# A change to a kernel

A Trainium2 kernel in Tile. Each change is traced through the code before it is run; then its result is given, and at the end why.

## The inputs

From the reference program:

~~~python
kernel_name = 'mk_decoder_preln_d1_seqx_r2_f0b5b6'
~~~

The reference program's inputs, by name, type and shape:

~~~text
x: float32 [2, 2048, 512]
ctx_1024: float32 [2, 77, 512]
L0_attn_W_q: float32 [512, 512]
L0_attn_W_k: float32 [512, 512]
L0_attn_W_v: float32 [512, 512]
L0_attn_W_o: float32 [512, 512]
L0_ffn_weights: float32 [512, 512]
L0_ffn_scale: float32 [512]
L0_ffn_bias: float32 [512]
~~~

## The kernel

This version passes the check below.

~~~python
import math
from contextlib import ExitStack
import concourse.bass as bass
import concourse.tile as tile
from concourse import mybir
from concourse.masks import make_identity
from concourse._compat import with_exitstack
F32 = mybir.dt.float32
AF = mybir.ActivationFunctionType
ALU = mybir.AluOpType
AX = mybir.AxisListType
P = 128
B, S, D = 2, 2048, 512
H, DK = 16, 32
C = 77
ND = D // P
BLK = 512
NB = S // BLK
CPB = BLK // P
NCH = S // P
SCALE = 1.0 / math.sqrt(DK)
EPS = 1e-5
MAX_VAL = 100.0
GELU_C = math.sqrt(2.0 / math.pi)
@with_exitstack
def decoder_layer(
    ctx: ExitStack,
    tc: tile.TileContext,
    x: bass.AP,
    ctx_kv: bass.AP,
    ctx_t: bass.AP,
    wq_t: bass.AP,
    wk_t: bass.AP,
    wv_t: bass.AP,
    wo_t: bass.AP,
    wf_t: bass.AP,
    f_scale: bass.AP,
    f_bias: bass.AP,
    rope_cos: bass.AP,
    rope_sin: bass.AP,
    out: bass.AP,
):
    nc = tc.nc
    const = ctx.enter_context(tc.tile_pool(name="const", bufs=1))
    kvq = ctx.enter_context(tc.tile_pool(name="kvq", bufs=1))
    xpool = ctx.enter_context(tc.tile_pool(name="xpool", bufs=2))
    espool = ctx.enter_context(tc.tile_pool(name="es", bufs=4))
    work = ctx.enter_context(tc.tile_pool(name="work", bufs=6))
    small = ctx.enter_context(tc.tile_pool(name="small", bufs=2))
    ps_sc = ctx.enter_context(tc.tile_pool(name="ps_sc", bufs=2, space=bass.MemoryType.PSUM))
    ps_acc = ctx.enter_context(tc.tile_pool(name="ps_acc", bufs=1, space=bass.MemoryType.PSUM))
    ps_m = ctx.enter_context(tc.tile_pool(name="ps_m", bufs=2, space=bass.MemoryType.PSUM))
    def load_x(b, blk):
        t = xpool.tile([P, CPB, D], F32, tag="x", name=f"x_{b}_{blk}")
        nc.sync.dma_start(
            t, x[b, blk * BLK : (blk + 1) * BLK, :].rearrange("(c p) d -> p c d", p=P)
        )
        return t
    def load_w(src, name):
        t = const.tile([P, ND, D], F32, tag=name, name=name)
        nc.sync.dma_start(t, src.rearrange("(i p) o -> p i o", p=P))
        return t
    x_first = load_x(0, 0)
    wq = load_w(wq_t, "wq")
    wk = load_w(wk_t, "wk")
    wv = load_w(wv_t, "wv")
    cos = const.tile([P, NCH, DK], F32, tag="cos", name="cos")
    sin = const.tile([P, NCH, DK], F32, tag="sin", name="sin")
    nc.sync.dma_start(cos, rope_cos.rearrange("(c p) d -> p c d", p=P))
    nc.sync.dma_start(sin, rope_sin.rearrange("(c p) d -> p c d", p=P))
    ident = const.tile([P, P], F32, tag="ident", name="ident")
    make_identity(nc, ident)
    ones = const.tile([P, P], F32, tag="ones", name="ones")
    nc.vector.memset(ones, 1.0)
    eps = const.tile([P, 1], F32, tag="eps", name="eps")
    nc.vector.memset(eps, EPS)
    negpads = []
    for i in range(2):
        t = const.tile([P, CPB, P], F32, tag=f"negpad{i}", name=f"negpad{i}")
        nc.gpsimd.memset(t, 0.0)
        negpads.append(t)
    late = {}
    def late_loads():
        late["wo"] = load_w(wo_t, "wo")
        wf = load_w(wf_t, "wf")
        nc.vector.tensor_scalar(wf, wf, 0.0, 2.0, ALU.is_ge, ALU.mult)
        nc.vector.tensor_scalar_add(wf, wf, -1.0)
        late["wf"] = wf
        for name, src in (("fs", f_scale), ("fb", f_bias)):
            t = const.tile([P, D], F32, tag=name, name=name)
            nc.sync.dma_start(t, src.to_broadcast([P, D]))
            late[name] = t
        for b in range(B):
            t = const.tile([C, D], F32, tag=f"ctx{b}", name=f"ctx{b}")
            nc.sync.dma_start(t, ctx_kv[b])
            tt = const.tile([P, ND, C], F32, tag=f"ctxT{b}", name=f"ctxT{b}")
            nc.sync.dma_start(tt, ctx_t[b].rearrange("(i p) c -> p i c", p=P))
            late["ctx", b] = t, tt
    def chunk_stats(xb, c, mv):
        st = small.tile([P, 6], F32, tag="st", name="st", bufs=4)
        nc.vector.bn_stats(st, xb[:, c, :])
        nc.vector.bn_aggr(mv[:, c, :], st)
    def block_rstd(mv):
        rstd = small.tile([P, CPB], F32, tag="rstd", name="rstd")
        nc.scalar.activation(rstd, mv[:, :, 1], AF.Sqrt, bias=eps)
        nc.vector.reciprocal(rstd, rstd)
        return rstd
    def normed_transposed(xb, c, mv, rstd, dst):
        xn = work.tile([P, D], F32, tag="w", name="xn")
        nc.vector.tensor_scalar(
            xn, xb[:, c, :], mv[:, c, 0:1], rstd[:, c : c + 1], ALU.subtract, ALU.mult
        )
        pt = ps_m.tile([P, ND, P], F32, tag="m", name="pt")
        for i in range(ND):
            nc.tensor.transpose(pt[:, i, :], xn[:, i * P : (i + 1) * P], ident)
        nc.scalar.copy(dst, pt)
    def project_batch(b, first):
        q_t, k_t, v_n = [], [], []
        held = None
        def transpose_qk(blk, c, qk):
            pt = ps_sc.tile([P, 2, ND, P], F32, tag="sc", name="ptqk")
            flat = qk.rearrange("p a d -> p (a d)")
            for a in range(2):
                for i in range(ND):
                    j = a * ND + i
                    nc.tensor.transpose(pt[:, a, i, :], flat[:, j * P : (j + 1) * P], ident)
            cols = slice(c * P, (c + 1) * P)
            nc.scalar.copy(q_t[blk][:, :, cols], pt[:, 0])
            nc.vector.tensor_copy(k_t[blk][:, :, cols], pt[:, 1])
        for blk in range(NB):
            xb = first if blk == 0 else nxt
            if blk + 1 < NB:
                nxt = load_x(b, blk + 1)
            q_t.append(kvq.tile([P, ND, BLK], F32, tag=f"q{blk}", name=f"q_{b}_{blk}"))
            k_t.append(kvq.tile([P, ND, BLK], F32, tag=f"k{blk}", name=f"k_{b}_{blk}"))
            mv = small.tile([P, CPB, 2], F32, tag="mv", name="mv")
            for c in range(CPB):
                chunk_stats(xb, c, mv)
            rstd = block_rstd(mv)
            for c in range(CPB):
                ch = blk * CPB + c
                xnt = work.tile([P, ND, P], F32, tag="w", name="xnt")
                normed_transposed(xb, c, mv, rstd, xnt)
                pqk = ps_sc.tile([P, 2, D], F32, tag="sc", name="pqk")
                for a, w in enumerate((wq, wk)):
                    for i in range(ND):
                        nc.tensor.matmul(
                            pqk[:, a, :], xnt[:, i, :], w[:, i, :], start=(i == 0), stop=(i == ND - 1)
                        )
                pv = ps_m.tile([P, D], F32, tag="m", name="pv")
                for i in range(ND):
                    nc.tensor.matmul(pv, xnt[:, i, :], wv[:, i, :], start=(i == 0), stop=(i == ND - 1))
                v = kvq.tile([P, D], F32, tag=f"v{ch}", name=f"v_{b}_{ch}")
                nc.scalar.copy(v, pv)
                v_n.append(v)
                heads = pqk.rearrange("p a (h d) -> p (a h) d", d=DK)
                pairs = pqk.rearrange("p a (h i t) -> p (a h) i t", i=DK // 2, t=2)
                t1 = espool.tile([P, 2, D], F32, tag="es", name="t1")
                t2 = espool.tile([P, 2, D], F32, tag="es", name="t2")
                t2p = t2.rearrange("p a (h i t) -> p (a h) i t", i=DK // 2, t=2)
                sinp = sin[:, ch, :].rearrange("p (i t) -> p i t", t=2)
                nc.vector.tensor_tensor(
                    t1.rearrange("p a (h d) -> p (a h) d", d=DK),
                    heads,
                    cos[:, ch, None, :].to_broadcast([P, 2 * H, DK]),
                    ALU.mult,
                )
                for t in range(2):
                    nc.vector.tensor_tensor(
                        t2p[:, :, :, t],
                        pairs[:, :, :, 1 - t],
                        sinp[:, None, :, t].to_broadcast([P, 2 * H, DK // 2]),
                        ALU.mult,
                    )
                nc.gpsimd.tensor_add(t1, t1, t2)
                if held is not None:
                    transpose_qk(*held)
                held = (blk, c, t1)
                background(1)
        transpose_qk(*held)
        return q_t, k_t, v_n
    def after_attention(b, blk, ot):
        wo, wf, fs, fb = late["wo"], late["wf"], late["fs"], late["fb"]
        ctxn, ctxt = late["ctx", b]
        xb = load_x(b, blk)
        yield
        mv = small.tile([P, CPB, 2], F32, tag="mv", name="mv2")
        for c in range(CPB):
            cols = slice(c * P, (c + 1) * P)
            po = ps_m.tile([P, D], F32, tag="m", name="po")
            for i in range(ND):
                nc.tensor.matmul(po, ot[:, i, cols], wo[:, i, :], start=(i == 0), stop=(i == ND - 1))
            nc.vector.tensor_add(xb[:, c, :], po, xb[:, c, :])
            chunk_stats(xb, c, mv)
            yield
        rstd = block_rstd(mv)
        yield
        for c in range(CPB):
            normed_transposed(xb, c, mv, rstd, ot[:, :, c * P : (c + 1) * P])
            yield
        ph = ps_m.tile([C, BLK], F32, tag="m", name="ph")
        for i in range(ND):
            nc.tensor.matmul(ph, ctxt[:, i, :], ot[:, i, :], start=(i == 0), stop=(i == ND - 1))
        h = work.tile([C, BLK], F32, tag="w", name="h")
        nc.vector.tensor_copy(h, ph)
        u = work.tile([C, BLK], F32, tag="w", name="u")
        nc.gpsimd.tensor_mul(u, h, h)
        nc.gpsimd.tensor_scalar(u, u, 0.044715, 1.0, ALU.mult, ALU.add)
        nc.gpsimd.tensor_mul(u, u, h)
        nc.scalar.activation(u, u, AF.Tanh, scale=GELU_C)
        nc.vector.tensor_scalar(u, u, 1.0, 0.5, ALU.add, ALU.mult)
        nc.gpsimd.tensor_mul(u, u, h)
        yield
        yield
        mv = small.tile([P, CPB, 2], F32, tag="mv", name="mv3")
        for c in range(CPB):
            px = ps_m.tile([P, D], F32, tag="m", name="px")
            nc.tensor.matmul(px, u[:, c * P : (c + 1) * P], ctxn, start=True, stop=True)
            nc.vector.tensor_add(xb[:, c, :], px, xb[:, c, :])
            chunk_stats(xb, c, mv)
            yield
        rstd = block_rstd(mv)
        yield
        for c in range(CPB):
            normed_transposed(xb, c, mv, rstd, ot[:, :, c * P : (c + 1) * P])
            yield
        for c in range(CPB):
            pf = ps_m.tile([P, D], F32, tag="m", name="pf")
            for i in range(ND):
                nc.tensor.matmul(
                    pf, ot[:, i, c * P : (c + 1) * P], wf[:, i, :], start=(i == 0), stop=(i == ND - 1)
                )
            y = work.tile([P, D], F32, tag="w", name="y")
            nc.vector.tensor_mul(y, pf, fs)
            nc.gpsimd.tensor_add(y, y, fb)
            nc.vector.tensor_scalar(y, y, -MAX_VAL, MAX_VAL, ALU.max, ALU.min)
            nc.gpsimd.tensor_add(xb[:, c, :], xb[:, c, :], y)
            r0 = blk * BLK + c * P
            nc.sync.dma_start(out[b, r0 : r0 + P, :], xb[:, c, :])
            yield
    queue = []
    def background(n):
        while queue and n > 0:
            if next(queue[0], queue) is queue:
                queue.pop(0)
            else:
                n -= 1
    def drain():
        while queue:
            background(1)
    def attend_batch(b, q_t, k_t, v_n):
        blocks = [(qb, g) for qb in range(NB) for g in range(ND)]
        state = {}
        def pass1_half(n, u, hp):
            qb, g = blocks[n]
            c, kb = divmod(u, NB)
            mx = state["mx", n]
            ps = ps_sc.tile([P, 2, BLK], F32, tag="sc", name="ps1")
            for j in range(2):
                r = slice((2 * hp + j) * DK, (2 * hp + j + 1) * DK)
                nc.tensor.matmul(
                    ps[:, j, :],
                    q_t[qb][r, g, c * P : (c + 1) * P],
                    k_t[kb][r, g, :],
                    start=True,
                    stop=True,
                )
            nc.vector.tensor_reduce(mx[:, c, 2 * hp : 2 * hp + 2, kb], ps, AX.X, ALU.max)
        def pass1_begin(n):
            state["mx", n] = small.tile([P, CPB, 4, NB], F32, tag="mx", name="mx")
        def pass1_end(n):
            mx = state.pop(("mx", n))
            pad = negpads[n % 2]
            nc.vector.tensor_reduce(
                pad.rearrange("p c (h z) -> p c h z", z=DK)[:, :, :, 0], mx, AX.X, ALU.max, negate=True
            )
            pt = ps_m.tile([P, CPB, P], F32, tag="m", name="ptm")
            for c in range(CPB):
                nc.tensor.transpose(pt[:, c, :], pad[:, c, :], ident)
            neg = small.tile([P, BLK], F32, tag="neg", name="neg")
            nc.vector.tensor_copy(neg, pt.rearrange("p c q -> p (c q)"))
            state["neg", n] = neg
        def pass2_half(n, kc, hp):
            qb, g = blocks[n]
            neg = state["neg", n]
            kb, c = divmod(kc, CPB)
            ps = ps_sc.tile([P, 2, BLK], F32, tag="sc", name="ps2")
            for j in range(2):
                r = slice((2 * hp + j) * DK, (2 * hp + j + 1) * DK)
                nc.tensor.matmul(
                    ps[:, j, :],
                    k_t[kb][r, g, c * P : (c + 1) * P],
                    q_t[qb][r, g, :],
                    start=True,
                    stop=False,
                )
            for j in range(2):
                r0 = (2 * hp + j) * DK
                nc.tensor.matmul(
                    ps[:, j, :], ones[r0 : r0 + 1, :], neg[r0 : r0 + 1, :], start=False, stop=True
                )
            es = espool.tile([P, 2, BLK], F32, tag="es", name="es")
            nc.scalar.activation(es, ps, AF.Exp, scale=SCALE)
            return es
        def weigh(n, kc, pair):
            qb, g = blocks[n]
            if kc == 0:
                state["acc"] = (
                    ps_acc.tile([P, BLK], F32, tag="num", name="num"),
                    ps_acc.tile([P, BLK], F32, tag="den", name="den"),
                )
            num, den = state["acc"]
            for dst, lhs in ((num, v_n[kc]), (den, None)):
                for h in range(4):
                    r = slice(h * DK, (h + 1) * DK)
                    w = ones[:, 0:DK] if lhs is None else lhs[:, g * P + h * DK : g * P + (h + 1) * DK]
                    nc.tensor.matmul(
                        dst[r, :], w, pair[h // 2][:, h % 2, :], start=(kc == 0), stop=(kc == NCH - 1)
                    )
            if kc == NCH - 1:
                finish(n, num, den)
        def finish(n, num, den):
            qb, g = blocks[n]
            nsb = work.tile([P, BLK], F32, tag="w", name="nsb")
            nc.scalar.copy(nsb, num)
            dsb = work.tile([P, BLK], F32, tag="w", name="dsb")
            nc.vector.tensor_copy(dsb, den)
            def piece(i):
                cols = slice(i * P, (i + 1) * P)
                nc.vector.reciprocal(dsb[:, cols], dsb[:, cols])
                nc.gpsimd.tensor_mul(q_t[qb][:, g, cols], nsb[:, cols], dsb[:, cols])
                if i == CPB - 1 and g == ND - 1:
                    queue.append(after_attention(b, qb, q_t[qb]))
            pieces.extend((piece, i) for i in range(CPB))
        pieces = []
        pending = None
        steps = [(n, kc) for n in range(len(blocks)) for kc in range(NCH)]
        pass1_begin(0)
        for u in range(NCH):
            pass1_half(0, u, 0)
            pass1_half(0, u, 1)
            background(1)
        pass1_end(0)
        early = NCH - 2
        for n, kc in steps:
            ahead = []
            if n + 1 < len(blocks):
                if kc == 0:
                    pass1_begin(n + 1)
                if kc < early:
                    ahead = [
                        (u, hp)
                        for u in range(kc * NCH // early, (kc + 1) * NCH // early)
                        for hp in range(2)
                    ]
                elif kc == early:
                    pass1_end(n + 1)
            half = len(ahead) // 2
            for u, hp in ahead[:half]:
                pass1_half(n + 1, u, hp)
            first = pass2_half(n, kc, 0)
            if pending is not None:
                weigh(*pending)
            for u, hp in ahead[half:]:
                pass1_half(n + 1, u, hp)
            pair = (first, pass2_half(n, kc, 1))
            pending = (n, kc, pair)
            if pieces:
                f, i = pieces.pop(0)
                f(i)
            elif kc % 2 == 0:
                background(1)
        weigh(*pending)
        while pieces:
            f, i = pieces.pop(0)
            f(i)
    for b in range(B):
        qkv = project_batch(b, x_first if b == 0 else x_next)
        if b == 0:
            late_loads()
        drain()
        attend_batch(b, *qkv)
        if b + 1 < B:
            x_next = load_x(b + 1, 0)
    drain()
def kernel(**inputs):
    import numpy as _np
    import concourse.bacc as _bacc
    import concourse.tile as _tile
    from concourse import mybir as _mybir
    from concourse.bass_utils import run_bass_kernel_spmd as _run
    f32 = _np.float32
    inv_freq = f32(1.0) / _np.power(f32(10000.0), _np.arange(0, DK, 2, dtype=f32) / f32(DK))
    angle = _np.arange(S, dtype=f32)[:, None] * inv_freq.astype(f32)
    sin = _np.sin(angle)
    def flipped(name):
        a = _np.asarray(inputs[name])
        return _np.swapaxes(a, -1, -2)
    given = {
        "x": inputs["x"],
        "ctx": inputs["ctx_1024"],
        "ctx_t": flipped("ctx_1024"),
        "wq_t": flipped("L0_attn_W_q"),
        "wk_t": flipped("L0_attn_W_k"),
        "wv_t": flipped("L0_attn_W_v"),
        "wo_t": flipped("L0_attn_W_o"),
        "wf_t": flipped("L0_ffn_weights"),
        "f_scale": _np.asarray(inputs["L0_ffn_scale"]).reshape(1, D),
        "f_bias": _np.asarray(inputs["L0_ffn_bias"]).reshape(1, D),
        "rope_cos": _np.repeat(_np.cos(angle), 2, axis=1),
        "rope_sin": _np.stack([-sin, sin], axis=-1).reshape(S, DK),
    }
    nc = _bacc.Bacc("TRN2", target_bir_lowering=False, num_devices=1)
    arrays, args = {}, []
    for name, a in given.items():
        a = _np.ascontiguousarray(a)
        arrays[f"in_{name}_dram"] = a
        args.append(
            nc.dram_tensor(f"in_{name}_dram", a.shape, _mybir.dt.from_np(a.dtype), kind="ExternalInput").ap()
        )
    args.append(nc.dram_tensor("out_0_dram", (B, S, D), F32, kind="ExternalOutput").ap())
    with _tile.TileContext(nc) as tc:
        decoder_layer(tc, *args)
    r = _run(nc, [arrays], core_ids=[0])
    return r.results[0]["out_0_dram"]
~~~

## The check

Each version is built for the chip and then run in the instruction-level simulator with its race detector on. The run must end, and the outputs must be finite and agree with the reference within bounds. A version can fail by a data race, a semaphore race, a deadlock, NaN or inf, wrong values, a read of memory that it has not written, or a refusal by the build. The simulator fills memory that was never written with NaN and refuses most reads of bytes that still belong to an earlier tile. Tile gives a tile its slot at its first write; tiles of one tag take their slots in the order in which the code first writes them, while other ready work may be reordered; a deadlock over slots is found when the kernel is built. The race detector takes semaphore waits and drains, with what follows from them, as order. Queue order serves between TensorE's matmuls and transposes, except in the row-tile case below; on another engine it does not order a compute instruction's write after an earlier compute instruction's read, whatever the distance. It also counts as data races, when nothing orders them, two engines on one PSUM bank and 32-partition quadrant, reads included; two matmuls from different row tiles of one tiling mode into one bank and quadrant; and two Pool instructions in which different Q7 cores both read or both write the same 16 partitions, the cores being counted from each operand's start partition. A wait on an engine's compute instruction covers its earlier compute instructions. Most reads of SBUF or PSUM bytes last written under another tensor's name are refused, padding included.

## Change 1, to the kernel above

~~~diff
--- before.py
+++ after.py
@@ -43,42 +43,33 @@
     nc = tc.nc
     const = ctx.enter_context(tc.tile_pool(name="const", bufs=1))
     kvq = ctx.enter_context(tc.tile_pool(name="kvq", bufs=1))
-    xpool = ctx.enter_context(tc.tile_pool(name="xpool", bufs=2))
-    espool = ctx.enter_context(tc.tile_pool(name="es", bufs=4))
-    work = ctx.enter_context(tc.tile_pool(name="work", bufs=6))
+    xpool = ctx.enter_context(tc.tile_pool(name="xpool", bufs=6))
+    spool = ctx.enter_context(tc.tile_pool(name="spool", bufs=5))
+    work = ctx.enter_context(tc.tile_pool(name="work", bufs=4))
     small = ctx.enter_context(tc.tile_pool(name="small", bufs=2))
-    ps_sc = ctx.enter_context(tc.tile_pool(name="ps_sc", bufs=2, space=bass.MemoryType.PSUM))
-    ps_acc = ctx.enter_context(tc.tile_pool(name="ps_acc", bufs=1, space=bass.MemoryType.PSUM))
-    ps_m = ctx.enter_context(tc.tile_pool(name="ps_m", bufs=2, space=bass.MemoryType.PSUM))
-    def load_x(b, blk):
-        t = xpool.tile([P, CPB, D], F32, tag="x", name=f"x_{b}_{blk}")
-        nc.sync.dma_start(
-            t, x[b, blk * BLK : (blk + 1) * BLK, :].rearrange("(c p) d -> p c d", p=P)
-        )
+    ps_s = ctx.enter_context(tc.tile_pool(name="ps_s", bufs=3, space=bass.MemoryType.PSUM))
+    ps_acc = ctx.enter_context(tc.tile_pool(name="ps_acc", bufs=2, space=bass.MemoryType.PSUM))
+    ps_m = ctx.enter_context(tc.tile_pool(name="ps_m", bufs=3, space=bass.MemoryType.PSUM))
+    def load_x(b, ch):
+        t = xpool.tile([P, D], F32, tag="x", name=f"x_{b}_{ch}")
+        nc.sync.dma_start(t, x[b, ch * P : (ch + 1) * P, :])
         return t
     def load_w(src, name):
         t = const.tile([P, ND, D], F32, tag=name, name=name)
         nc.sync.dma_start(t, src.rearrange("(i p) o -> p i o", p=P))
         return t
-    x_first = load_x(0, 0)
+    x_next = [load_x(0, 0), load_x(0, 1)]
     wq = load_w(wq_t, "wq")
     wk = load_w(wk_t, "wk")
     wv = load_w(wv_t, "wv")
-    cos = const.tile([P, NCH, DK], F32, tag="cos", name="cos")
-    sin = const.tile([P, NCH, DK], F32, tag="sin", name="sin")
+    cos = const.tile([P, NCH, DK // 2], F32, tag="cos", name="cos")
+    sin = const.tile([P, NCH, DK // 2], F32, tag="sin", name="sin")
     nc.sync.dma_start(cos, rope_cos.rearrange("(c p) d -> p c d", p=P))
     nc.sync.dma_start(sin, rope_sin.rearrange("(c p) d -> p c d", p=P))
     ident = const.tile([P, P], F32, tag="ident", name="ident")
     make_identity(nc, ident)
-    ones = const.tile([P, P], F32, tag="ones", name="ones")
-    nc.vector.memset(ones, 1.0)
     eps = const.tile([P, 1], F32, tag="eps", name="eps")
     nc.vector.memset(eps, EPS)
-    negpads = []
-    for i in range(2):
-        t = const.tile([P, CPB, P], F32, tag=f"negpad{i}", name=f"negpad{i}")
-        nc.gpsimd.memset(t, 0.0)
-        negpads.append(t)
     late = {}
     def late_loads():
         late["wo"] = load_w(wo_t, "wo")
@@ -90,113 +81,101 @@
             t = const.tile([P, D], F32, tag=name, name=name)
             nc.sync.dma_start(t, src.to_broadcast([P, D]))
             late[name] = t
-        for b in range(B):
-            t = const.tile([C, D], F32, tag=f"ctx{b}", name=f"ctx{b}")
-            nc.sync.dma_start(t, ctx_kv[b])
-            tt = const.tile([P, ND, C], F32, tag=f"ctxT{b}", name=f"ctxT{b}")
-            nc.sync.dma_start(tt, ctx_t[b].rearrange("(i p) c -> p i c", p=P))
-            late["ctx", b] = t, tt
-    def chunk_stats(xb, c, mv):
-        st = small.tile([P, 6], F32, tag="st", name="st", bufs=4)
-        nc.vector.bn_stats(st, xb[:, c, :])
-        nc.vector.bn_aggr(mv[:, c, :], st)
-    def block_rstd(mv):
-        rstd = small.tile([P, CPB], F32, tag="rstd", name="rstd")
-        nc.scalar.activation(rstd, mv[:, :, 1], AF.Sqrt, bias=eps)
+    def load_ctx(b):
+        t = const.tile([C, D], F32, tag="ctx", name=f"ctx_{b}")
+        nc.sync.dma_start(t, ctx_kv[b])
+        tt = const.tile([P, ND, C], F32, tag="ctxT", name=f"ctxT_{b}")
+        nc.sync.dma_start(tt, ctx_t[b].rearrange("(i p) c -> p i c", p=P))
+        late["ctx"] = t, tt
+    def chunk_stats(xc, mv):
+        st = small.tile([P, 6], F32, tag="st", name="st")
+        nc.vector.bn_stats(st, xc)
+        nc.vector.bn_aggr(mv, st)
+    def rstd_of(var, n):
+        rstd = small.tile([P, n], F32, tag=f"rstd{n}", name="rstd")
+        nc.scalar.activation(rstd, var, AF.Sqrt, bias=eps)
         nc.vector.reciprocal(rstd, rstd)
         return rstd
-    def normed_transposed(xb, c, mv, rstd, dst):
+    def normed_transposed(xc, mean, rstd, dst):
         xn = work.tile([P, D], F32, tag="w", name="xn")
-        nc.vector.tensor_scalar(
-            xn, xb[:, c, :], mv[:, c, 0:1], rstd[:, c : c + 1], ALU.subtract, ALU.mult
-        )
+        nc.vector.tensor_scalar(xn, xc, mean, rstd, ALU.subtract, ALU.mult)
         pt = ps_m.tile([P, ND, P], F32, tag="m", name="pt")
         for i in range(ND):
             nc.tensor.transpose(pt[:, i, :], xn[:, i * P : (i + 1) * P], ident)
         nc.scalar.copy(dst, pt)
-    def project_batch(b, first):
+    def project_batch(b, ahead):
         q_t, k_t, v_n = [], [], []
         held = None
-        def transpose_qk(blk, c, qk):
-            pt = ps_sc.tile([P, 2, ND, P], F32, tag="sc", name="ptqk")
-            flat = qk.rearrange("p a d -> p (a d)")
-            for a in range(2):
+        def transpose_qk(ch, qk):
+            blk, c = divmod(ch, CPB)
+            cols = slice(c * P, (c + 1) * P)
+            for a, (t, copy) in enumerate(((q_t, nc.scalar.copy), (k_t, nc.vector.tensor_copy))):
+                pt = ps_m.tile([P, ND, P], F32, tag="m", name="ptqk")
                 for i in range(ND):
-                    j = a * ND + i
-                    nc.tensor.transpose(pt[:, a, i, :], flat[:, j * P : (j + 1) * P], ident)
-            cols = slice(c * P, (c + 1) * P)
-            nc.scalar.copy(q_t[blk][:, :, cols], pt[:, 0])
-            nc.vector.tensor_copy(k_t[blk][:, :, cols], pt[:, 1])
-        for blk in range(NB):
-            xb = first if blk == 0 else nxt
-            if blk + 1 < NB:
-                nxt = load_x(b, blk + 1)
-            q_t.append(kvq.tile([P, ND, BLK], F32, tag=f"q{blk}", name=f"q_{b}_{blk}"))
-            k_t.append(kvq.tile([P, ND, BLK], F32, tag=f"k{blk}", name=f"k_{b}_{blk}"))
-            mv = small.tile([P, CPB, 2], F32, tag="mv", name="mv")
-            for c in range(CPB):
-                chunk_stats(xb, c, mv)
-            rstd = block_rstd(mv)
-            for c in range(CPB):
-                ch = blk * CPB + c
-                xnt = work.tile([P, ND, P], F32, tag="w", name="xnt")
-                normed_transposed(xb, c, mv, rstd, xnt)
-                pqk = ps_sc.tile([P, 2, D], F32, tag="sc", name="pqk")
-                for a, w in enumerate((wq, wk)):
-                    for i in range(ND):
-                        nc.tensor.matmul(
-                            pqk[:, a, :], xnt[:, i, :], w[:, i, :], start=(i == 0), stop=(i == ND - 1)
-                        )
-                pv = ps_m.tile([P, D], F32, tag="m", name="pv")
+                    nc.tensor.transpose(pt[:, i, :], qk[:, a, i * P : (i + 1) * P], ident)
+                copy(t[blk][:, :, cols], pt)
+        for ch in range(NCH):
+            if ch == (NB - 1) * CPB:
+                drain()
+            xc = ahead.pop(0)
+            if ch + 2 < NCH:
+                ahead.append(load_x(b, ch + 2))
+            blk, c = divmod(ch, CPB)
+            if c == 0:
+                q_t.append(kvq.tile([P, ND, BLK], F32, tag=f"q{blk}", name=f"q_{b}_{blk}"))
+                k_t.append(kvq.tile([P, ND, BLK], F32, tag=f"k{blk}", name=f"k_{b}_{blk}"))
+            mv = small.tile([P, 2], F32, tag="mv1", name="mv")
+            chunk_stats(xc, mv)
+            rstd = rstd_of(mv[:, 1:2], 1)
+            xnt = work.tile([P, ND, P], F32, tag="w", name="xnt")
+            normed_transposed(xc, mv[:, 0:1], rstd, xnt)
+            pq = ps_s.tile([P, D], F32, tag="s", name="pq")
+            pk = ps_s.tile([P, D], F32, tag="s", name="pk")
+            pv = ps_s.tile([P, D], F32, tag="s", name="pv")
+            for dst, w in ((pq, wq), (pk, wk), (pv, wv)):
                 for i in range(ND):
-                    nc.tensor.matmul(pv, xnt[:, i, :], wv[:, i, :], start=(i == 0), stop=(i == ND - 1))
-                v = kvq.tile([P, D], F32, tag=f"v{ch}", name=f"v_{b}_{ch}")
-                nc.scalar.copy(v, pv)
-                v_n.append(v)
-                heads = pqk.rearrange("p a (h d) -> p (a h) d", d=DK)
-                pairs = pqk.rearrange("p a (h i t) -> p (a h) i t", i=DK // 2, t=2)
-                t1 = espool.tile([P, 2, D], F32, tag="es", name="t1")
-                t2 = espool.tile([P, 2, D], F32, tag="es", name="t2")
-                t2p = t2.rearrange("p a (h i t) -> p (a h) i t", i=DK // 2, t=2)
-                sinp = sin[:, ch, :].rearrange("p (i t) -> p i t", t=2)
-                nc.vector.tensor_tensor(
-                    t1.rearrange("p a (h d) -> p (a h) d", d=DK),
-                    heads,
-                    cos[:, ch, None, :].to_broadcast([P, 2 * H, DK]),
-                    ALU.mult,
+                    nc.tensor.matmul(dst, xnt[:, i, :], w[:, i, :], start=(i == 0), stop=(i == ND - 1))
+            v = kvq.tile([P, D], F32, tag=f"v{ch}", name=f"v_{b}_{ch}")
+            nc.scalar.copy(v, pv)
+            v_n.append(v)
+            r = spool.tile([P, 2, 2, D], F32, tag="s", name="r")
+            half = [P, H, DK // 2]
+            cs = cos[:, ch, None, :, None].to_broadcast(half + [2])
+            sn = sin[:, ch, None, :].to_broadcast(half)
+            for a, src in enumerate((pq, pk)):
+                pairs = src.rearrange("p (h i t) -> p h i t", i=DK // 2, t=2)
+                t1 = r[:, 0, a, :].rearrange("p (h i t) -> p h i t", i=DK // 2, t=2)
+                t2 = r[:, 1, a, :].rearrange("p (h i t) -> p h i t", i=DK // 2, t=2)
+                nc.vector.tensor_tensor(t1, pairs, cs, ALU.mult)
+                nc.vector.scalar_tensor_tensor(
+                    t2[:, :, :, 0], pairs[:, :, :, 1], -1.0, sn, ALU.mult, ALU.mult
                 )
-                for t in range(2):
-                    nc.vector.tensor_tensor(
-                        t2p[:, :, :, t],
-                        pairs[:, :, :, 1 - t],
-                        sinp[:, None, :, t].to_broadcast([P, 2 * H, DK // 2]),
-                        ALU.mult,
-                    )
-                nc.gpsimd.tensor_add(t1, t1, t2)
-                if held is not None:
-                    transpose_qk(*held)
-                held = (blk, c, t1)
-                background(1)
+                nc.vector.tensor_tensor(t2[:, :, :, 1], pairs[:, :, :, 0], sn, ALU.mult)
+            nc.gpsimd.tensor_add(r[:, 0], r[:, 0], r[:, 1])
+            if held is not None:
+                transpose_qk(*held)
+            held = (ch, r[:, 0])
+            background(2)
         transpose_qk(*held)
         return q_t, k_t, v_n
     def after_attention(b, blk, ot):
         wo, wf, fs, fb = late["wo"], late["wf"], late["fs"], late["fb"]
-        ctxn, ctxt = late["ctx", b]
-        xb = load_x(b, blk)
+        ctxn, ctxt = late["ctx"]
+        chunks = [slice(c * P, (c + 1) * P) for c in range(CPB)]
+        xs = [load_x(b, blk * CPB + c) for c in range(CPB)]
         yield
         mv = small.tile([P, CPB, 2], F32, tag="mv", name="mv2")
-        for c in range(CPB):
-            cols = slice(c * P, (c + 1) * P)
+        for c, cols in enumerate(chunks):
             po = ps_m.tile([P, D], F32, tag="m", name="po")
             for i in range(ND):
                 nc.tensor.matmul(po, ot[:, i, cols], wo[:, i, :], start=(i == 0), stop=(i == ND - 1))
-            nc.vector.tensor_add(xb[:, c, :], po, xb[:, c, :])
-            chunk_stats(xb, c, mv)
-            yield
-        rstd = block_rstd(mv)
+            nc.vector.tensor_add(xs[c], po, xs[c])
+            chunk_stats(xs[c], mv[:, c, :])
+            yield
+        rstd = rstd_of(mv[:, :, 1], CPB)
         yield
-        for c in range(CPB):
-            normed_transposed(xb, c, mv, rstd, ot[:, :, c * P : (c + 1) * P])
+        for c, cols in enumerate(chunks):
+            normed_transposed(xs[c], mv[:, c, 0:1], rstd[:, c : c + 1], ot[:, :, cols])
             yield
         ph = ps_m.tile([C, BLK], F32, tag="m", name="ph")
         for i in range(ND):
@@ -211,32 +190,29 @@
         nc.vector.tensor_scalar(u, u, 1.0, 0.5, ALU.add, ALU.mult)
         nc.gpsimd.tensor_mul(u, u, h)
         yield
+        mv = small.tile([P, CPB, 2], F32, tag="mv", name="mv3")
+        for c, cols in enumerate(chunks):
+            px = ps_m.tile([P, D], F32, tag="m", name="px")
+            nc.tensor.matmul(px, u[:, cols], ctxn, start=True, stop=True)
+            nc.vector.tensor_add(xs[c], px, xs[c])
+            chunk_stats(xs[c], mv[:, c, :])
+            yield
+        rstd = rstd_of(mv[:, :, 1], CPB)
         yield
-        mv = small.tile([P, CPB, 2], F32, tag="mv", name="mv3")
-        for c in range(CPB):
-            px = ps_m.tile([P, D], F32, tag="m", name="px")
-            nc.tensor.matmul(px, u[:, c * P : (c + 1) * P], ctxn, start=True, stop=True)
-            nc.vector.tensor_add(xb[:, c, :], px, xb[:, c, :])
-            chunk_stats(xb, c, mv)
-            yield
-        rstd = block_rstd(mv)
-        yield
-        for c in range(CPB):
-            normed_transposed(xb, c, mv, rstd, ot[:, :, c * P : (c + 1) * P])
-            yield
-        for c in range(CPB):
+        for c, cols in enumerate(chunks):
+            normed_transposed(xs[c], mv[:, c, 0:1], rstd[:, c : c + 1], ot[:, :, cols])
+            yield
+        for c, cols in enumerate(chunks):
             pf = ps_m.tile([P, D], F32, tag="m", name="pf")
             for i in range(ND):
-                nc.tensor.matmul(
-                    pf, ot[:, i, c * P : (c + 1) * P], wf[:, i, :], start=(i == 0), stop=(i == ND - 1)
-                )
+                nc.tensor.matmul(pf, ot[:, i, cols], wf[:, i, :], start=(i == 0), stop=(i == ND - 1))
             y = work.tile([P, D], F32, tag="w", name="y")
             nc.vector.tensor_mul(y, pf, fs)
             nc.gpsimd.tensor_add(y, y, fb)
             nc.vector.tensor_scalar(y, y, -MAX_VAL, MAX_VAL, ALU.max, ALU.min)
-            nc.gpsimd.tensor_add(xb[:, c, :], xb[:, c, :], y)
+            nc.gpsimd.tensor_add(xs[c], xs[c], y)
             r0 = blk * BLK + c * P
-            nc.sync.dma_start(out[b, r0 : r0 + P, :], xb[:, c, :])
+            nc.sync.dma_start(out[b, r0 : r0 + P, :], xs[c])
             yield
     queue = []
     def background(n):
@@ -249,139 +225,117 @@
         while queue:
             background(1)
     def attend_batch(b, q_t, k_t, v_n):
-        blocks = [(qb, g) for qb in range(NB) for g in range(ND)]
-        state = {}
-        def pass1_half(n, u, hp):
-            qb, g = blocks[n]
-            c, kb = divmod(u, NB)
-            mx = state["mx", n]
-            ps = ps_sc.tile([P, 2, BLK], F32, tag="sc", name="ps1")
-            for j in range(2):
-                r = slice((2 * hp + j) * DK, (2 * hp + j + 1) * DK)
-                nc.tensor.matmul(
-                    ps[:, j, :],
-                    q_t[qb][r, g, c * P : (c + 1) * P],
-                    k_t[kb][r, g, :],
-                    start=True,
-                    stop=True,
-                )
-            nc.vector.tensor_reduce(mx[:, c, 2 * hp : 2 * hp + 2, kb], ps, AX.X, ALU.max)
-        def pass1_begin(n):
-            state["mx", n] = small.tile([P, CPB, 4, NB], F32, tag="mx", name="mx")
-        def pass1_end(n):
-            mx = state.pop(("mx", n))
-            pad = negpads[n % 2]
-            nc.vector.tensor_reduce(
-                pad.rearrange("p c (h z) -> p c h z", z=DK)[:, :, :, 0], mx, AX.X, ALU.max, negate=True
-            )
-            pt = ps_m.tile([P, CPB, P], F32, tag="m", name="ptm")
-            for c in range(CPB):
-                nc.tensor.transpose(pt[:, c, :], pad[:, c, :], ident)
-            neg = small.tile([P, BLK], F32, tag="neg", name="neg")
-            nc.vector.tensor_copy(neg, pt.rearrange("p c q -> p (c q)"))
-            state["neg", n] = neg
-        def pass2_half(n, kc, hp):
-            qb, g = blocks[n]
-            neg = state["neg", n]
-            kb, c = divmod(kc, CPB)
-            ps = ps_sc.tile([P, 2, BLK], F32, tag="sc", name="ps2")
-            for j in range(2):
-                r = slice((2 * hp + j) * DK, (2 * hp + j + 1) * DK)
-                nc.tensor.matmul(
-                    ps[:, j, :],
-                    k_t[kb][r, g, c * P : (c + 1) * P],
-                    q_t[qb][r, g, :],
-                    start=True,
-                    stop=False,
-                )
-            for j in range(2):
-                r0 = (2 * hp + j) * DK
-                nc.tensor.matmul(
-                    ps[:, j, :], ones[r0 : r0 + 1, :], neg[r0 : r0 + 1, :], start=False, stop=True
-                )
-            es = espool.tile([P, 2, BLK], F32, tag="es", name="es")
-            nc.scalar.activation(es, ps, AF.Exp, scale=SCALE)
-            return es
-        def weigh(n, kc, pair):
-            qb, g = blocks[n]
-            if kc == 0:
-                state["acc"] = (
-                    ps_acc.tile([P, BLK], F32, tag="num", name="num"),
-                    ps_acc.tile([P, BLK], F32, tag="den", name="den"),
-                )
-            num, den = state["acc"]
-            for dst, lhs in ((num, v_n[kc]), (den, None)):
-                for h in range(4):
-                    r = slice(h * DK, (h + 1) * DK)
-                    w = ones[:, 0:DK] if lhs is None else lhs[:, g * P + h * DK : g * P + (h + 1) * DK]
+        pairs = [
+            (qb, g, c, hp) for qb in range(NB) for g in range(ND) for c in range(CPB) for hp in range(2)
+        ]
+        units = {}
+        class Pair:
+            def __init__(self, qb, g, c, hp):
+                self.qb, self.g, self.hp = qb, g, hp
+                self.cols = slice(c * P, (c + 1) * P)
+                self.rows = [slice((2 * hp + j) * DK, (2 * hp + j + 1) * DK) for j in range(2)]
+                if hp == 0:
+                    den = small.tile([P, 4], F32, tag="den", name="den", bufs=3)
+                    units[qb, g, c] = {"den": den}
+                self.unit = units[qb, g, c]
+                self.s = [spool.tile([P, S], F32, tag="s", name="sc") for _ in range(2)]
+                self.mx = small.tile([P, 2, NB], F32, tag="mx", name="mx")
+            def scores(self, kb):
+                keys = slice(kb * BLK, (kb + 1) * BLK)
+                for j, r in enumerate(self.rows):
+                    ps = ps_s.tile([P, BLK], F32, tag="s", name="ps")
                     nc.tensor.matmul(
-                        dst[r, :], w, pair[h // 2][:, h % 2, :], start=(kc == 0), stop=(kc == NCH - 1)
+                        ps, q_t[self.qb][r, self.g, self.cols], k_t[kb][r, self.g, :], start=True, stop=True
                     )
-            if kc == NCH - 1:
-                finish(n, num, den)
-        def finish(n, num, den):
-            qb, g = blocks[n]
-            nsb = work.tile([P, BLK], F32, tag="w", name="nsb")
-            nc.scalar.copy(nsb, num)
-            dsb = work.tile([P, BLK], F32, tag="w", name="dsb")
-            nc.vector.tensor_copy(dsb, den)
-            def piece(i):
-                cols = slice(i * P, (i + 1) * P)
-                nc.vector.reciprocal(dsb[:, cols], dsb[:, cols])
-                nc.gpsimd.tensor_mul(q_t[qb][:, g, cols], nsb[:, cols], dsb[:, cols])
-                if i == CPB - 1 and g == ND - 1:
-                    queue.append(after_attention(b, qb, q_t[qb]))
-            pieces.extend((piece, i) for i in range(CPB))
-        pieces = []
-        pending = None
-        steps = [(n, kc) for n in range(len(blocks)) for kc in range(NCH)]
-        pass1_begin(0)
-        for u in range(NCH):
-            pass1_half(0, u, 0)
-            pass1_half(0, u, 1)
+                    nc.vector.tensor_scalar(
+                        self.s[j][:, keys],
+                        ps,
+                        SCALE,
+                        None,
+                        ALU.mult,
+                        ALU.max,
+                        accum_out=self.mx[:, j, kb : kb + 1],
+                    )
+            def exps(self):
+                neg = small.tile([P, 2], F32, tag="neg", name="neg")
+                nc.vector.tensor_reduce(neg, self.mx, AX.X, ALU.max, negate=True)
+                den = self.unit["den"]
+                for j in range(2):
+                    h = 2 * self.hp + j
+                    nc.scalar.activation(
+                        self.s[j], self.s[j], AF.Exp, bias=neg[:, j : j + 1], accum_out=den[:, h : h + 1]
+                    )
+                if self.hp == 1:
+                    nc.vector.reciprocal(den, den)
+                    wide = small.tile([P, 4, DK], F32, tag="wide", name="wide", bufs=1)
+                    nc.gpsimd.tensor_copy(wide, den[:, :, None].to_broadcast([P, 4, DK]))
+                    self.unit["wide"] = wide
+            def turn(self, quarter):
+                keys = slice(quarter * BLK, (quarter + 1) * BLK)
+                for j, s in enumerate(self.s):
+                    pt = ps_m.tile([P, CPB, P], F32, tag="m", name="ptw")
+                    for i in range(CPB):
+                        k0 = quarter * BLK + i * P
+                        nc.tensor.transpose(pt[:, i, :], s[:, k0 : k0 + P], ident)
+                    copy = nc.scalar.copy if 2 * quarter + j < 5 else nc.vector.tensor_copy
+                    copy(s[:, keys], pt.rearrange("p c q -> p (c q)"))
+            def weigh(self, quarter):
+                if "acc" not in self.unit:
+                    self.unit["acc"] = ps_acc.tile([P, 2, P], F32, tag="acc", name="acc")
+                acc = self.unit["acc"]
+                for kc in range(quarter * CPB, (quarter + 1) * CPB):
+                    for j, r in enumerate(self.rows):
+                        d0 = self.g * P + r.start
+                        nc.tensor.matmul(
+                            acc[r, 0, :],
+                            v_n[kc][:, d0 : d0 + DK],
+                            self.s[j][:, kc * P : (kc + 1) * P],
+                            start=(kc == 0),
+                            stop=(kc == NCH - 1),
+                        )
+                if self.hp == 1 and quarter == NB - 1:
+                    self.finish(acc)
+            def finish(self, acc):
+                num = small.tile([P, P], F32, tag="num", name="num")
+                nc.scalar.copy(num, acc[:, 0, :])
+                wide = self.unit["wide"].rearrange("p h d -> p (h d)")
+                nc.tensor.transpose(acc[:, 1, :], wide, ident)
+                dst = q_t[self.qb]
+                nc.vector.tensor_mul(dst[:, self.g, self.cols], num, acc[:, 1, :])
+                if self.g == ND - 1 and self.cols.stop == BLK:
+                    queue.append(after_attention(b, self.qb, dst))
+        cur = Pair(*pairs[0])
+        for kb in range(NB):
+            cur.scores(kb)
+        cur.exps()
+        prev = None
+        for n in range(len(pairs)):
+            nxt = Pair(*pairs[n + 1]) if n + 1 < len(pairs) else None
+            for quarter, blocks in enumerate(((0, 1), (2,), (3,), ())):
+                if nxt is not None:
+                    for kb in blocks:
+                        nxt.scores(kb)
+                        if kb == 0 and prev is not None:
+                            prev.weigh(NB - 1)
+                elif quarter == 0:
+                    prev.weigh(NB - 1)
+                cur.turn(quarter)
+                if quarter > 0:
+                    cur.weigh(quarter - 1)
+                if nxt is not None and quarter == 2:
+                    nxt.exps()
             background(1)
-        pass1_end(0)
-        early = NCH - 2
-        for n, kc in steps:
-            ahead = []
-            if n + 1 < len(blocks):
-                if kc == 0:
-                    pass1_begin(n + 1)
-                if kc < early:
-                    ahead = [
-                        (u, hp)
-                        for u in range(kc * NCH // early, (kc + 1) * NCH // early)
-                        for hp in range(2)
-                    ]
-                elif kc == early:
-                    pass1_end(n + 1)
-            half = len(ahead) // 2
-            for u, hp in ahead[:half]:
-                pass1_half(n + 1, u, hp)
-            first = pass2_half(n, kc, 0)
-            if pending is not None:
-                weigh(*pending)
-            for u, hp in ahead[half:]:
-                pass1_half(n + 1, u, hp)
-            pair = (first, pass2_half(n, kc, 1))
-            pending = (n, kc, pair)
-            if pieces:
-                f, i = pieces.pop(0)
-                f(i)
-            elif kc % 2 == 0:
-                background(1)
-        weigh(*pending)
-        while pieces:
-            f, i = pieces.pop(0)
-            f(i)
+            prev, cur = cur, nxt
+        prev.weigh(NB - 1)
     for b in range(B):
-        qkv = project_batch(b, x_first if b == 0 else x_next)
+        qkv = project_batch(b, x_next)
         if b == 0:
             late_loads()
         drain()
+        load_ctx(b)
         attend_batch(b, *qkv)
         if b + 1 < B:
-            x_next = load_x(b + 1, 0)
+            x_next = [load_x(b + 1, 0), load_x(b + 1, 1)]
     drain()
 def kernel(**inputs):
     import numpy as _np
@@ -392,7 +346,6 @@
     f32 = _np.float32
     inv_freq = f32(1.0) / _np.power(f32(10000.0), _np.arange(0, DK, 2, dtype=f32) / f32(DK))
     angle = _np.arange(S, dtype=f32)[:, None] * inv_freq.astype(f32)
-    sin = _np.sin(angle)
     def flipped(name):
         a = _np.asarray(inputs[name])
         return _np.swapaxes(a, -1, -2)
@@ -407,8 +360,8 @@
         "wf_t": flipped("L0_ffn_weights"),
         "f_scale": _np.asarray(inputs["L0_ffn_scale"]).reshape(1, D),
         "f_bias": _np.asarray(inputs["L0_ffn_bias"]).reshape(1, D),
-        "rope_cos": _np.repeat(_np.cos(angle), 2, axis=1),
-        "rope_sin": _np.stack([-sin, sin], axis=-1).reshape(S, DK),
+        "rope_cos": _np.cos(angle),
+        "rope_sin": _np.sin(angle),
     }
     nc = _bacc.Bacc("TRN2", target_bir_lowering=False, num_devices=1)
     arrays, args = {}, []
~~~

### Trace

1. The hunks, in order.
- Pools: `xpool` 6 slots of `[P, D]`; `spool` 5 slots, tag "s"; `work` 4; PSUM `ps_s` 3, `ps_acc` 2, `ps_m` 3; `load_x` per chunk; `cos`/`sin` width 16; `ones` and `negpads` go.
- `load_ctx` with one-slot tags "ctx", "ctxT"; `rstd_of`; per-chunk projection into `pq`, `pk`, `pv`; rope into `r` (spool); `drain()` at ch 12; `after_attention` on four `xs` tiles.
- Tail of `after_attention`: one `yield` fewer, chunk indexing.
- `attend_batch` rewritten as `Pair`: `scores`, `exps`, `turn`, `weigh`, `finish`; `acc` is `[P, 2, P]`; main loop.
- Host: `sin` variable removed.
- Host: `rope_cos`, `rope_sin` are `[S, 16]`.

2. PSUM space. `ps_s` tiles are `[P, 512]` fp32, one bank: 3. `acc` is 1 KiB padded to a bank: 2. `ps_m`: 3. Total 8 of 8.

3. SBUF in bytes per partition. const: five weights 40960, cos and sin 2048, ident 512, eps 32, fs and fb 4096, ctx 2048, ctxT 1248 (1232 padded): 50944. kvq: 8 × 8192 + 16 × 2048 = 98304. xpool 12288. spool 40960. work 8192. small: st 64, rstd1 64, rstd4 64, mv1 64, mv 64, den 96, mx 64, neg 64, wide 512, num 1024: 2080. Total 212768. The Trainium skill, "SBUF — State Buffer", puts usable space near 208 KiB, 212992 bytes. The margin is small, at most 224 bytes; it fits by this sum, with the exact limit and the scratch of `make_identity` not printed.

4. Rope. `t1 = pairs * cs`; `t2[...,0] = pairs[...,1] * -1 * sn`; `t2[...,1] = pairs[...,0] * sn`. This equals the old `[-sin, sin]` form. Each instruction has one PSUM input and runs on VectorE. All of `r` is written before the Pool add. `pq`, `pk`, `pv` fill the three `ps_s` slots and are read within the same chunk, so the next chunk only waits on earlier code.

5. x slots. Batch 1 starts with two prefetched tiles; the queued generator for block 3 loads four: 6. The prefetch `load_x(b+1, 0..1)` is issued before the generator's first step. At ch 0: `load_x(1, 2)` is the third live tile, then `background(2)` loads four more while chunk 0's tile has been read: live are chunks 1, 2 and four `xs`, 6. At ch 1, `load_x(1, 3)` comes before chunk 1's reads in code and needs a seventh slot. It waits for chunk 1's release, whose readers (stats, `xn`) do not depend on that load, and other ready work may be reordered. The wait resolves. The generator has 26 steps; 12 chunks × 2 give 24, and `drain()` at ch 12 finishes it before `q3` of batch 1 is first written at ch 13. No cycle there.

6. spool slots in the pair loop. Pair n holds two tiles, pair n−1 still holds two until `prev.weigh(3)`. `nxt.scores(0)` first writes `s[0]` (fifth slot), then `s[1]` needs a sixth. Does it wait on `prev.weigh(3)`, which follows in code? That weigh needs `prev.turn(3)` copies from the last trip and `acc`, neither of which depends on `nxt.s[1]`. The j = 1 score matmul only needs a `ps_s` slot. The PE proceeds to weigh, `prev.s` is released, and the VectorE write goes on. For hp = 1, `finish` adds a VectorE `tensor_mul` after the blocked write, but the release does not need it. Closed.

7. `wide`, one slot. Unit u's `wide` is written in the trip where its hp = 0 pair is `cur` (quarter 2); unit u−1's `finish` ran at quarter 0 of that same trip. Order holds. `acc` with 2 slots and `den` with 3 are ample.

8. `scores`. The two matmuls use rows 0–31 and 32–63 (or 64–95, 96–127), different row tiles, each into its own `ps` tile and so its own bank. `tensor_scalar(..., SCALE, None, ALU.mult, ALU.max, accum_out=...)`: the output is the scaled score and the accumulator takes the max over the block. How the builder treats `op1` with a `None` second scalar is not in the printed lines. All four `kb` columns of `mx` are written by quarter 2, before `nxt.exps()`. Exp uses `bias=neg` on already scaled scores; `den[:, h]` sums all 2048 keys.

9. `turn` in place. Quarter q transposes `s[:, k0:k0+P]` for its four chunks into `pt`, then copies back to `s[:, keys]`: block kc now holds keys on partitions, queries on columns. The copy depends on all four transposes through `pt`. One engine reads each `pt`. `weigh(q−1)` follows `turn(q)`, and `weigh(3)` follows `turn(3)`.

10. `weigh` accumulation. `acc[r, 0, :]` with `r` one quadrant per head; K = 128, output 32 partitions. hp = 0: `start` at kc = 0 for quadrants 0 and 1, issued in trip n quarter 1; kc 12–15 in trip n+1 quarter 0. hp = 1 starts quadrants 2, 3 in trip n+1 quarter 1. The Trainium skill, "PSUM — Partial Sum Buffer", states that the first-matmul flag clears bits only for the bank and quadrants written, so the groups are independent. These are column tiles with full rows; queue order serves.

11. `finish`. `nc.scalar.copy(num, acc[:, 0, :])` reads the bank; `nc.tensor.transpose(acc[:, 1, :], wide, ident)` writes the same bank at other columns; `tensor_mul` reads `acc[:, 1, :]`. Two engines on one bank: is the copy ordered against the transpose? Both are within the tensor `acc`, and Tile serialises same-bank pairs of two engines within a tensor. The transpose clears bits but the sums are already copied. The multiply depends on `num` and on the transpose. `wide` is `[queries, (h d)]`; transposed it gives `[(h d), queries]`, the layout of `num`. It holds reciprocals, taken before the copy.

12. Overwrite of `q_t[qb][:, g, cols]`: both pairs of the unit read those columns in `scores`, at least two trips earlier. The generator for block qb is queued after its last unit, and 32 trips cover 26 steps.

13. Pool. New: `tensor_copy(wide, ...)` and the add on `r`, all operands from partition 0, so each core keeps its own 16 partitions. `u`, `h` are unchanged in form.

14. `ctx`, one slot. `load_ctx(1)` follows `drain()`, so block 3 of batch 0 has read the old tiles; generators take `late["ctx"]` at their first step, before it is replaced. `work` with 4 slots: `u` lives across yields, during projection `xnt` and `xn` add two; within 4.

15. No fault follows from the printed lines. The thinnest points are the small SBUF margin and the accumulator form in `scores`. The riskiest new access is the transpose into `acc[:, 1, :]` beside ScalarE's read, closed by both living in the one tile `acc = ps_acc.tile([P, 2, P], ...)`. The forecast is a pass.

Verdict before the run: it passes the check (chance of passing: 60 in 100).

### Result

The version passed the check.

## Why change 1 passed

A near version deadlocked:

~~~text
DeadlockException: Deadlock detected!
Tile q_1_3_17140 (needed by I-17249, InstTensorCopy from kernel.py::116) is waiting for a slot of tag 'q3' of pool 'kvq' (bufs=1); all of that tag's slots are held by q_0_3_759.
Tile x_1_2_21308 (needed by I-21309, InstDMACopy from kernel.py::55) is waiting for a slot of tag 'x' of pool 'xpool' (bufs=6); all of that tag's slots are held by x_0_12_16428, x_0_13_16430, x_0_14_16432, x_0_15_16434, x_1_0_21304, x_1_1_21306.
Tile ptqk_17368 (needed by I-17369, InstMatmult from kernel.py::115) is waiting for a slot of tag 'm' of pool 'ps_m' (bufs=3); all of that tag's slots are held by ptqk_17244, ptqk_17303, ptqk_17362.
[cut]
~~~

From that version to this one:

~~~diff
--- before.py
+++ after.py
@@ -116,4 +116,6 @@
                 copy(t[blk][:, :, cols], pt)
         for ch in range(NCH):
+            if ch == (NB - 1) * CPB:
+                drain()
             xc = ahead.pop(0)
             if ch + 2 < NCH:
@@ -154,5 +156,5 @@
                 transpose_qk(*held)
             held = (ch, r[:, 0])
-            background(1)
+            background(2)
         transpose_qk(*held)
         return q_t, k_t, v_n
@@ -314,9 +316,10 @@
                     for kb in blocks:
                         nxt.scores(kb)
+                        if kb == 0 and prev is not None:
+                            prev.weigh(NB - 1)
+                elif quarter == 0:
+                    prev.weigh(NB - 1)
                 cur.turn(quarter)
-                if quarter == 0:
-                    if prev is not None:
-                        prev.weigh(NB - 1)
-                else:
+                if quarter > 0:
                     cur.weigh(quarter - 1)
                 if nxt is not None and quarter == 2:
~~~

The weakest place is batch 1's projection, where block 3's `after_attention` of batch 0 still uses `q_0_3` as `ot`. Tag `q3` has one slot, and a tag's tiles are first written in code order (the check's rule).

The generator has 24 yields. `q_1_3` is first written at ch 13 by `copy(t[blk][:, :, cols], pt)`. With `background(1)` only 13 steps precede it, so `q_1_3_17140` waits for `q_0_3_759`. Each stuck copy keeps its `ptqk` slot. Three of them, likely the q halves of chunks 12 to 14, fill tag 'm', and `ptqk_17368` waits. The generator's remaining `pt` and `pf` tiles come later in 'm', so `q_0_3` is never released. The `x_1_2_21308` line is likely a consequence: its late id fits batch 1's own `after_attention` loads, behind the four stuck `xs`.

The original kernel also had `background(1)`, but its `ptqk` came from `ps_sc`, which the generator does not use. This change moved `ptqk` to `ps_m`.

Here `background(2)` issues all 24 steps in ch 0 to 11. The `drain()` at ch 12 then only removes the spent generator, though it guards the order for any step count. Either line alone: not run. The pass settles nothing about the chip.

The trace in hindsight. Step 5 decided it: the generator is finished before `q3` is written at ch 13. It did not name the `ptqk` move into 'm' that makes this order necessary.

False steps:
- Step 5, "has 26 steps": there are 24, so `background(2)` finishes the work, not `drain()`.
- Step 12, "cover 26 steps": again 24.

Step 3's 212768 bytes recount correctly, and the build accepted them. Step 8 rested on unprinted builder behaviour for `accum_out`, and step 11 on Tile ordering same-bank accesses within `acc`; the pass settles both for the simulator.

To carry over. When a change moves a PSUM tile into a tag that an interleaved generator also uses, count the generator's yields against the first write of any one-slot tile it still holds. Readers blocked on that slot can fill the shared tag before the generator's later tiles get a turn.
